# A change to a kernel

A Trainium2 kernel in raw Bass. Each change is traced through the code before it is run; then its result is given, and at the end why.

## The inputs

From the reference program:

~~~python
kernel_name = 'mk_decoder_preln_d1_seqx_r2_3ebc81'
~~~

The reference program's inputs, by name, type and shape:

~~~text
x: float32 [4, 2048, 512]
ctx_1024: float32 [4, 77, 512]
L0_attn_log_dt: float32 [64]
L0_attn_log_Lambda_real: float32 [64]
L0_attn_Lambda_imag: float32 [64]
L0_attn_V: complex64 [64, 64]
L0_attn_Vinv: complex64 [64, 64]
L0_xattn_Wq: float32 [512, 512]
L0_xattn_Wk: float32 [512, 512]
L0_xattn_Wv: float32 [512, 512]
L0_xattn_Wo: float32 [512, 512]
L0_ffn_W_exp: float32 [512, 2048]
L0_ffn_b_exp: float32 [2048]
L0_ffn_up_weights: float32 [11, 1024, 2, 2]
L0_ffn_up_bias: float32 [2048]
L0_ffn_down_weights: float32 [11, 1024, 2, 2]
L0_ffn_W_con: float32 [2048, 512]
L0_ffn_b_con: float32 [512]
L0_ffn_down_bias: float32 [512]
~~~

## The kernel

This version passes the check below. Parts that the changes do not touch are left out, as marked.

~~~python
import concourse.bass as bass
from concourse import mybir
from contextlib import ExitStack
import math
def decoder_layer(nc, x, ctxT, log_dt, log_re, lam_im, vt, vinv, wqT, wkT, wvT, woT, wexpT, bexp, upbias,
                  lo_up, lo_dn, hi_up, hi_dn, wcon, bcon, dbias, ident_in, out):
    F32, F32R, I32 = mybir.dt.float32, mybir.dt.float32r, mybir.dt.int32
    ALU = mybir.AluOpType
    ACT = mybir.ActivationFunctionType
    AX = mybir.AxisListType
    P = 128
    NB, S, D = x.shape
    HS = vt.shape[0]
    L = ctxT.shape[2] // x.shape[0]
    HID = wexpT.shape[0]
    NH = 16
    HD = D // NH
    KC = D // P
# ... lines 19 to 28 left out
    MC = HID // P
# ... lines 30 to 32 left out
    GT = 512
    LG = P // MC
    XS = 5
    STAGES = 8
    T = GT // P
    NG = NB * S // GT
# ... lines 39 to 58 left out
    v_d = nc.dram_tensor("v_scratch", [2, NB * L, D], F32).ap()
    wl_d = nc.dram_tensor("wlow_scratch", [HID, D], F32).ap()
    wh_d = nc.dram_tensor("whigh_scratch", [HID, D], F32).ap()
    wu_d = nc.dram_tensor("wu_scratch", [MC, P, D], F32).ap()
    wd_d = nc.dram_tensor("wd_scratch", [MC, P, D], F32).ap()
    b_d = [nc.dram_tensor(n, [4, D], F32).ap() for n in ("blow_scratch", "bhigh_scratch")]
# ... lines 65 to 82 left out
    ident = keep.put("ident", [P, P], F32)
# ... lines 84 to 121 left out
    while len(stage_at) < STAGES:
        stage_at.append(r1.at)
        r1.at += 4 * D
    stage = [nc.alloc_sbuf_tensor_at(f"stage{i}", [P, D], F32, offset=at) for i, at in enumerate(stage_at)]
# ... lines 126 to 171 left out
    qh = r2.put("qh", [P, KC, GT], F32R)
    ql = r2.put("ql", [P, KC, GT], F32R)
# ... lines 174 to 211 left out
    xth, xtl = [t for _, t in sorted(xth, key=lambda v: v[0])], [t for _, t in sorted(xtl, key=lambda v: v[0])]
    U = nc.alloc_sbuf_tensor_at("U", [P, 4, GT], F32, offset=after_keep + 4 * T * D)
    before = spots[-1] + 8 * GT
# ... lines 215 to 230 left out
    G = [[nc.alloc_sbuf_tensor_at(f"G{q}_{c}", [P, GT], F32, offset=places[4 * c + q]) for c in range(HC)] for q in range(4)]
# ... lines 232 to 235 left out
    with ExitStack() as ctx:
        def sem(name):
            return ctx.enter_context(nc.semaphore(name))
        ps = ctx.enter_context(nc.psum_tensor("ps", [P, 8, 512], F32))
# ... lines 240 to 251 left out
        kv_pe, kv_hi, kv_lo = sem("kv_pe"), sem("kv_hi"), sem("kv_lo")
        kt_stored, v_stored = sem("kt_stored"), sem("v_stored")
        lo_step, tup_ready, tdn_ready = sem("lo_step"), sem("tup_ready"), sem("tdn_ready")
        bits_step, mq_ready = sem("bits_step"), sem("mq_ready")
        piece_pe, piece_act = sem("piece_pe"), sem("piece_act")
        stage_out = [sem(f"stage_out{i}") for i in range(STAGES)]
        x_loaded, x1_stored = [sem(f"x_loaded{i}") for i in range(XS)], sem("x1_stored")
        ln_step, ln_var, ln_pow, ln_ready = sem("ln_step"), sem("ln_var"), sem("ln_pow"), sem("ln_ready")
        half_ready, xn1_ready = sem("half_ready"), sem("xn1_ready")
        t1_done, hi1_done, lo1_done = sem("t1_done"), sem("hi1_done"), sem("lo1_done")
        s5_done, x1_ready = sem("s5_done"), sem("x1_ready")
        x1_loaded, x2_stored = sem("x1_loaded"), sem("x2_stored")
        wq_loaded, wq_hi, wq_lo = sem("wq_loaded"), sem("wq_hi"), sem("wq_lo")
        wo_loaded, wo_hi, wo_lo = sem("wo_loaded"), sem("wo_hi"), sem("wo_lo")
        k_zero, v_zero, k_loaded, v_loaded = sem("k_zero"), sem("v_zero"), sem("k_loaded"), sem("v_loaded")
        p_zero = sem("p_zero")
# ... lines 268 to 273 stand in the diff
        wc_loaded, wc_step, wc_ready = sem("wc_loaded"), sem("wc_step"), sem("wc_ready")
        wc_hi, wc_lo, wc_stored = sem("wc_hi"), sem("wc_lo"), sem("wc_stored")
        ob_loaded, ob_ready, out_stored = sem("ob_loaded"), sem("ob_ready"), sem("out_stored")
        x2_loaded = [sem(f"x2_loaded{i}") for i in range(2)]
        w_loaded = [sem(f"w_loaded{i}") for i in range(RING)]
        xn3_ready, x3_pe, x3_raw, x3_mix = sem("xn3_ready"), sem("x3_pe"), sem("x3_raw"), sem("x3_mix")
        x3_hi, x3_lo = sem("x3_hi"), sem("x3_lo")
        unit_done, first_copied, up_sum, gelu_done = sem("unit_done"), sem("first_copied"), sem("up_sum"), sem("gelu_done")
        mix_done, t1_mixed, t4_half, t4_mixed = sem("mix_done"), sem("t1_mixed"), sem("t4_half"), sem("t4_mixed")
        g_hi, g_lo = sem("g_hi"), sem("g_lo")
        xr_loaded, xr_ready, dn_sum, x_added, x_last = sem("xr_loaded"), sem("xr_ready"), sem("dn_sum"), sem("x_added"), sem("x_last")
        x_pre, last_half = sem("x_pre"), sem("last_half")
        LN_STEPS = 4
        HB = 2
        P_SLOT = {2: 0, 3: 4, 0: 14, 1: 21}
        O_SLOT = {2: 3, 3: 7, 0: 18, 1: 20}
        X_SLOT = (9, 11, 17, 19)
        V_SLOT = (8, 10, 12, 13)
        Q_SLOT = 24
        FIRST_X, FIRST_Q = (8, 10, 11, 12), (17, 20, 24, 27)
        x_slot = lambda g, c: X_SLOT[c] if g else FIRST_X[c]
        q_slot = lambda g, o: Q_SLOT + o if g else FIRST_Q[o]
        SLOTS, HI_SLOTS = 28, 24
# ... lines 297 to 299 left out
        hi_slot = lambda g, n: n - sum(o_slot(g, t) < n for t in range(T)) if g else n - 4
        used_slots = set()
        for g in range(NG + 2):
            for t in range(T):
                late = t > 1
                if 0 <= g - late < NG:
                    used_slots.update(SLOTS * g + p_slot(g, t) + q for q in range(3))
                if 0 <= g - 1 - late < NG:
                    used_slots.add(SLOTS * g + o_slot(g, t))
                if 0 <= g - 1 < NG:
                    used_slots.add(SLOTS * g + v_slot(g, t))
                if g + 1 < NG:
                    used_slots.update((SLOTS * g + x_slot(g, t), SLOTS * g + q_slot(g, t)))
# ... lines 313 to 352 left out
        class Slots:
# ... lines 354 to 357 left out
            def done(self, ins, n):
                ins.then_inc(self.s, n - self.last)
                self.last = n
# ... lines 361 to 372 left out
        assert [(h, c) for h, _, _, c, _ in pieces] == [(0, 0), (1, 0), (1, 1), (2, 1), (3, 1), (3, 2), (3, 2)]
        def split3(pe, bank, parts, first=True, last=True, go_on=False):
# ... lines 375 to 381 left out
        LU, BL, DH, UH, BH, DL = 0, MC, MC + 4, 2 * MC + 4, 3 * MC + 4, 3 * MC + 8
        YG_AT, XG_AT, YD_AT = 3, 6, 10
        PIECES = 4 * MC + 8
        PER_GROUP = [0, 0, 6, 6, 5, 5, 5, 5, 5, 5, 5, 5, 5, 5, 5, 5]
        assert sum(PER_GROUP) == PIECES and len(PER_GROUP) == NG
        VALUES_AT = (0, 2), (1, 0), (1, 2)
        stage_turns = lambda n, i: 16 * ((n - i + STAGES - 1) // STAGES)
# ... lines 389 to 398 left out
        def _(sp):
# ... lines 400 to 406 left out
            sp.dma_start(ident[:, :], ident_in).then_inc(ident_loaded, 16)
# ... lines 408 to 432 left out
                sp.wait_ge(kv_lo, KC + VT)
                for hl, t in ((0, vsh), (1, vsl)):
                    full = NB * L // P
                    sp.dma_start(v_d[hl, 0:full * P].rearrange("(i p) n -> p i n", p=P), raw(t[:, 0:full, :])).then_inc(v_stored, 16)
                    sp.dma_start(v_d[hl, full * P:], raw(t[0:v_rows[full], full, :])).then_inc(v_stored, 16)
                sp.dma_start(hw[0][:, :, :, :, :, :], by_row(hi_up)).then_inc(hw_loaded[0], 16)
            def load_k(b):
                for hl, t in ((0, kh), (1, kl)):
                    sp.dma_start(raw(t[:, b % 2, :, 0:L]), kt_d[hl, :, :, b * L:(b + 1) * L]).then_inc(k_loaded, 16)
            def load_v(b):
                for hl, t in ((0, vh), (1, vl)):
                    for h, r, n, c, at in pieces:
                        to = V_AT[c] + h * HD
                        src = v_d[hl, b * L + r:b * L + r + n, :].rearrange("k (f n) -> k f n", f=KC)
                        sp.dma_start(raw(t[at:at + n, :, to:to + HD]),
                                     src[:, :, h * HD:(h + 1) * HD]).then_inc(v_loaded, 16)
# ... lines 449 to 469 stand in the diff
            def bias_rows(n):
                if n == DH + 3:
                    staged(DH)
                    sp.dma_start(bg[:, :], b_d[0].rearrange("a (q j) -> (a q) j", j=MC)).then_inc(bg_loaded, 16)
                elif n == DL + 3:
                    staged(DL)
                    sp.dma_start(ubs[:, :], b_d[1].rearrange("a (q p) -> p (a q)", p=P), allow_slow_non_contiguous=True).then_inc(ubs_loaded, 16)
            def quarter(g):
                if YG_AT <= g < YG_AT + 4:
                    q = g - YG_AT
                    sp.wait_ge(piece_pe, LU + 4 * q + 4)
                    w = wcon.rearrange("(p j) n -> p j n", j=MC)
                    sp.dma_start(yg[:, 4 * q:4 * q + 4, :], w[:, 4 * q:4 * q + 4, :]).then_inc(yg_loaded[q], 16)
                if XG_AT <= g < XG_AT + 4:
                    q = g - XG_AT
                    staged(BL)
                    sp.wait_ge(v_stored, 64)
                    by_group = wl_d.rearrange("(p j) n -> p j n", j=MC)
                    sp.dma_start(xg[:, 4 * q:4 * q + 4, :], by_group[:, 4 * q:4 * q + 4, :]).then_inc(xg_loaded[q], 16)
                if YD_AT <= g < YD_AT + 4:
                    q = g - YD_AT
                    staged(UH)
                    sp.wait_ge(piece_pe, UH + 4 * q + 4)
                    by_chunk = wh_d.rearrange("(c p) n -> p c n", p=P)
                    sp.dma_start(yd[:, 4 * q:4 * q + 4, :], by_chunk[:, 4 * q:4 * q + 4, :]).then_inc(yd_loaded[q], 16)
# ... lines 495 to 501 stand in the diff
                    if c == 0:
                        quarter(g)
                    if c == 1:
                        if g:
                            stored(sp, x1_stored, g - 1)
                        if g and g + 4 < NG:
                            load_x(g + 4)
                        n = g - (NG - 3)
                        if n in (0, 1):
                            after(sp, x1_loaded, n * 16)
                            sp.dma_start(x1[:, n, :, :], x1_ld[n]).then_inc(x1_loaded, 16)
                sp.wait_ge(x1_ready, KC * g + KC)
                sp.dma_start(x1_st[g], xa[:, xslot(g), :, :]).then_inc(x1_stored, 16)
                if g == NG - 3:
                    sp.wait_ge(k_zero, 1)
                    load_k(0)
                if g == 11:
                    sp.wait_ge(piece_pe, UH)
# ... lines 520 to 528 left out
            def store_x2(g):
                sp.wait_ge(dve_slot, SLOTS * g + o_slot(g, 3) + 1)
# ... lines 531 to 536 left out
            def load_wc(n):
                for i, out in enumerate(stage_out):
                    sp.wait_ge(out, stage_turns(PIECES, i))
                after(sp, wc_stored, 32 * n)
                d, c = (wu_d, n) if n < HC else (wd_d, n - HC)
# ... lines 542 to 557 left out
            for g in range(2, NG - 2):
# ... lines 559 to 562 left out
                if b and g % GB == 0:
# ... lines 564 to 566 left out
                    sp.wait_ge(pe_slot, SLOTS * g + V_SLOT[-1] + 1)
# ... lines 568 to 580 left out
            sp.wait_ge(pe_slot, SLOTS * (NG - 1))
# ... lines 582 to 588 left out
            sp.wait_ge(pe_slot, SLOTS * NG + V_SLOT[-1] + 1)
# ... lines 590 to 626 left out
        def _(pool):
# ... lines 628 to 630 left out
            def low_paths(w, up, loaded, ready, stages=range(1, LOS)):
                pool.wait_ge(loaded, 16)
                for s in stages:
# ... lines 634 to 641 left out
                    ins = nc.gpsimd.tensor_tensor(new, new, old, ALU.mult)
# ... lines 643 to 705 left out
            for g in range(NG - 1):
# ... lines 707 to 725 left out
                if g == NG - 3:
                    pool.wait_ge(piece_pe, DL)
# ... lines 728 to 740 left out
            def norm(g, has):
                if not has(0):
                    return
                if has(1):
                    rsqrt(NG + 1 + g, xn2_ready, g + 1)
                if g == 0:
                    for i, out in enumerate(stage_out):
                        pool.wait_ge(out, stage_turns(PIECES, i))
# ... lines 749 to 795 left out
        def _(act):
            A = nc.scalar.activation
            col = lambda k: sm[:, k:k + 1]
            act.wait_ge(s5_dve, 1)
            A(col(13), col(12), ACT.Sin)
            A(col(14), col(12), ACT.Sin, scale=0.5).then_inc(s5_act, 1)
            def apply_tile(xs, xn, t):
                return A(xn[:, t, :], xs[:, t, :], ACT.Identity, bias=nmr[:, t:t + 1], scale=rstd[:, t:t + 1])
# ... lines 804 to 807 left out
            def apply1(g, tiles=range(T)):
                act.wait_ge(ln_ready, g + 1)
                after(act, t1_done, KC * g)
                for t in tiles:
                    pairs = xn1[:, t // 2 * 2 * D:(t // 2 + 1) * 2 * D].rearrange("p (b t n) -> p t b n", t=2, n=HS)
                    A(pairs[:, t % 2], xa[:, xslot(g), t, :].rearrange("p (b n) -> p b n", n=HS), ACT.Identity,
                      bias=nmr[:, t:t + 1], scale=rstd[:, t:t + 1]).then_inc(xn1_ready, 1)
            def hi1_piece(g, c):
                act.wait_ge(t1_done, KC * g + c + 1)
                A(xt1h[:, g % 2, c, :], ps[:, c, :], ACT.Copy).then_inc(hi1_done, 1)
# ... lines 818 to 820 left out
            def key_hi(f):
                act.wait_ge(kv_pe, f + 1)
                A(kth[:, f, :], ps[:, 4 + f, 0:NB * L], ACT.Copy).then_inc(kv_hi, 1)
            def value_hi(k):
                act.wait_ge(kv_pe, KC + k + 1)
                A(vsh[0:v_rows[k], k, :], ps[0:v_rows[k], 6 + k % 2, :], ACT.Copy).then_inc(kv_hi, 1)
            act.wait_ge(r_zero, 1)
            for k in range(NB):
                if k > 1:
                    apply1(0, range(2 * k - 4, 2 * k - 2))
                act.wait_ge(s5_pe, k + 1)
                if k < NB - 1:
                    act.wait_ge(s5_dve, 4 + k)
                for h in range(min(2, NB - k)):
                    half = slice(h * HS, (h + 1) * HS)
                    hi = A(rh[half, (k + h) * HS:(k + h + 1) * HS], ps[half, k, 0:HS], ACT.Copy, scale=2.0)
                hi.then_inc(r_hi, 1)
            for c in range(KC):
                hi1_piece(0, c)
            key_hi(0)
            key_hi(1)
# ... lines 842 to 848 stand in the diff
                rows = 1 if BL <= n < DH or BH <= n < DL else P
                ins = A(stage[n % STAGES][0:rows, :], bank[0:rows], ACT.Copy)
                ins.then_inc(piece_act, 1)
            def apply2(g):
                act.wait_ge(ln_ready, NG + g + 1)
                apply(x1[:, g % 4], xn2, xn2_ready)
            def hi_pre(out, n):
                act.wait_ge(pre_pe, n + 1)
                A(out, ps[:, n % KC, :], ACT.Copy).then_inc(pre_hi, 1)
            for g in range(NG):
                for c in range(KC):
                    for d in {0: (0, 1), 1: (2, 3)}.get(c, ()):
                        if g + 1 < NG:
                            hi1_piece(g + 1, d)
                    if c > 1 and g + 2 < NG:
                        apply1(g + 2, range(2 * c - 4, 2 * c - 2))
                    if (g, c) in VALUES_AT:
                        value_hi(VALUES_AT.index((g, c)))
                    if g == 2 and c == 0:
                        act.wait_ge(tup_ready, 1)
                        act.wait_ge(tdn_ready, 1)
                    if g == NG - 2 and c == 1:
                        act.wait_ge(wq_loaded, 16)
                        act.wait_ge(x1_stored, 16 * (NG - 4))
                        A(wqh[:, :, :], wq_raw[:, :, :], ACT.Copy, scale=SCALE).then_inc(wq_hi, 1)
                    if g == NG - 1 and c == 2:
                        apply2(0)
                    for n in pieces_at(g, c):
                        piece_back(n)
# ... lines 878 to 883 stand in the diff
                    apply2(1)
            def apply3(g, a=0, b=T):
                act.wait_ge(ln_ready, 2 * NG + g + 1)
                xs = X[:, g % 2 * T:(g % 2 + 1) * T]
                for t in range(a, b):
                    ins = apply_tile(xs, xs, t)
                if b == T:
                    ins.then_inc(xn3_ready, 1)
            def raw_x(p, i, bank, to=None):
                act.wait_ge(x3_pe, 8 * p + i + 1)
                if p:
                    act.wait_ge(t1_mixed, HC * (p - 1) + i + 1)
                to = i if to is None else to
                A(rawx[:, to // 2, to % 2, :], ps[:, bank, :], ACT.Copy).then_inc(x3_raw, 1)
            def hi_x3(p, o):
                act.wait_ge(x3_raw, 8 * p + (8 if p or o not in (B11, B21) else 4))
                after(act, x3_mix, 4 * p + MIX_BEFORE[o])
                A(xth[o][:, :, :], rawx[:, X_SOURCE[o]], ACT.Copy).then_inc(x3_hi, 1)
            def high_weights(n):
                act.wait_ge(wc_ready, n + 1)
                A(wc_h[:, :, :], wc_s[:, :, :], ACT.Copy).then_inc(wc_hi, 1)
            def load_table(func):
                act.wait_ge(half_ready, 1)
                A(unused[:, :], mhalf[:, 0:1], func)
            load_table(ACT.Exp)
            his = Slots(act_hi, HI_SLOTS)
            def attn_act(g, has):
                his.start()
                def hi(out, n):
                    act.wait_ge(pe_slot, SLOTS * g + n + 1)
                    bank = ps[:, 4 + n % 4, :]
                    if len(out.shape) == 3:
                        bank = bank[0:out.shape[0]].rearrange("p (j n) -> p j n", j=4)
                    his.done(A(out, bank, ACT.Copy), hi_slot(g, n))
                def hi_p(t, d, qs=range(3)):
                    if has(d):
                        for q in qs:
                            part = (pth[:, 0:KC], pth[:, KC:2 * KC], pt2[0:KT])[q]
                            hi(part[:, :, t * P:(t + 1) * P], p_slot(g, t) + q)
                def hi_x(c):
                    if has(1):
                        hi(xt2h[:, c, :], x_slot(g, c))
                def hi_v(f):
# ... lines 927 to 933 stand in the diff
                        act.wait_ge(top_ready, T * g + t + 1)
                        for h in range(HB, HPC):
                            for f in range(KC):
                                at, j = h * KC + f, f * HPC + h
                                e = A(es[t % 2][:, f, h * L:(h + 1) * L], ps[:, h, f * LP:f * LP + L], ACT.Exp,
                                      bias=rmax[:, t % 2, at:at + 1], accum_out=rsum[:, t % 2, j:j + 1])
                        e.then_inc(exp_ps, 1)
                        act.wait_ge(e_ready, T * g + t + 1)
                        e = es[t % 2][:, :, 0:HB * L]
                        A(e, e, ACT.Exp).then_inc(exp_done, 1)
                if g == 0:
                    exp(0)
                    for c in range(KC):
                        hi_x(c)
                    exp(1)
                    act.wait_ge(upb_ready, 1)
                    for i, out in enumerate(stage_out):
                        act.wait_ge(out, stage_turns(PIECES, i))
# ... lines 952 to 962 left out
                if g == 1:
                    act.wait_ge(wo_loaded, 16)
                    A(woh[:, :, :], wo_raw[:, :, :], ACT.Copy).then_inc(wo_hi, 1)
# ... lines 966 to 972 left out
                if has(1):
# ... lines 974 to 980 left out
                if g == 1:
                    high_weights(0)
                if g == NG:
                    apply3(1, 0, 2)
                exp(1)
                hi_v(1)
                hi_x(1)
                if g == NG:
                    apply3(1, 2, T)
                hi_v(2)
                hi_v(3)
                if g == NG:
                    hi_x3(0, B21)
                    for i in range(4, 8):
                        raw_x(0, i, i - 4, FIRST_TURN[i])
                    load_table(ACT.Gelu)
                    for o in FIRST_ORDER[2:]:
# ... lines 998 to 1004 stand in the diff
                hi_p(1, 0)
# ... lines 1006 to 1013 stand in the diff
                    act.wait_ge(x2_stored, 16 * NG)
                dst = G[q][c][:, :]
                A(dst, dst if src is None else src, ACT.Gelu, bias=up_b[:, chunk:chunk + 1]).then_inc(gelu_done, 1)
            def hi_g(p, e):
                o, c = divmod(e, HC)
                if o in (B11, B21, B22):
                    act.wait_ge(gelu_done, gelued(p, c, {B11: GELU_11, B21: GELU_21, B22: GELU_22}[o]))
                    src = G[{B11: Q11, B21: Q21, B22: Q22}[o]][c][:, :]
                elif o in (T2, T3):
                    act.wait_ge(mix_done, mixed(p, c, o))
                    src = G[Q12][c][:, :] if o == T3 else rawx[:, c // 2, c % 2, :]
                else:
                    act.wait_ge(t1_mixed if o == T1 else t4_mixed, HC * p + c + 1)
                    src = G[Q11 if o == T1 else Q21][c][:, :]
                if e >= GR:
                    act.wait_ge(unit_done, dn_unit(p, e - GR))
                elif p:
                    act.wait_ge(unit_done, unit(p, -1))
                A(gh[e % GR][:, :], src, ACT.Copy).then_inc(g_hi, 1)
            for p in range(NP):
                more = p < NP - 1
                for c in range(HC):
# ... lines 1036 to 1038 left out
                    elif c:
# ... lines 1040 to 1042 left out
                    A(U[:, 2 - 2 * (c % 2)], ps[:, 4 * (c % 2) + UP_BANK[A11], :], ACT.Copy).then_inc(first_copied, 1)
# ... lines 1044 to 1056 left out
                for e in range(GR, UNITS):
# ... lines 1058 to 1060 left out
                    if e == HC - 1 + GR:
                        act.wait_ge(unit_done, dn_unit(p, HC - 1))
                        act.wait_ge(up_sum, summed(p, HC - 1, SUM_12))
                        A(U[:, 0:2], ps[:, DN_BANK[A11]:DN_BANK[A11] + 2, :], ACT.Copy).then_inc(first_copied, 1)
# ... lines 1065 to 1070 left out
        def _(dve):
# ... lines 1072 to 1138 left out
            def bit_masks():
                dve.wait_ge(ident_loaded, 16)
                V.tensor_reduce(same[:, :], ident[:, :].rearrange("p (c l) -> p l c", l=LG), AX.X, ALU.add)
                for b in range(HIS):
                    cols = ident[:, :].rearrange("p (a v r) -> p v a r", v=2, r=LG << b)
# ... lines 1144 to 1146 left out
            sub = lambda o, a, b: V.tensor_tensor(o, a, b.bitcast(F32), ALU.subtract)
            def key_lo(f):
                dve.wait_ge(kv_hi, f + 1)
                sub(ktl[:, f, :], ps[:, 4 + f, 0:NB * L], kth[:, f, :]).then_inc(kv_lo, 1)
            def value_lo(k):
                dve.wait_ge(kv_hi, KC + k + 1)
                n = v_rows[k]
                sub(vsl[0:n, k, :], ps[0:n, 6 + k % 2, :], vsh[0:n, k, :]).then_inc(kv_lo, 1)
# ... lines 1155 to 1168 left out
            def lo1_piece(g, c):
                dve.wait_ge(hi1_done, KC * g + c + 1)
                sub(xt1l[:, g % 2, c, :], ps[:, c, :], xt1h[:, g % 2, c, :]).then_inc(lo1_done, 1)
# ... lines 1172 to 1185 left out
            def lo_pre(out, hi, n):
                dve.wait_ge(pre_hi, n + 1)
                sub(out, ps[:, n % KC, :], hi).then_inc(pre_lo, 1)
            for g in range(NG):
# ... lines 1190 to 1193 left out
                elif g == NG - 2:
# ... lines 1195 to 1235 left out
            def low_weights(n, part):
                dve.wait_ge(wc_hi, n + 1)
                ops = slice(0, 4) if part == 0 else slice(4, PROD)
                sub(wc_s[:, ops], wc_s[:, ops], wc_h[:, ops]).then_inc(wc_lo, 1)
            def mix_x(p, i):
# ... lines 1241 to 1249 left out
                elif i == 2:
# ... lines 1251 to 1253 left out
            def lo_x3(p, o):
                dve.wait_ge(x3_hi, x_split(p, o))
                sub(xtl[o][:, :, :], rawx[:, X_SOURCE[o]], xth[o][:, :, :]).then_inc(x3_lo, 1)
            los = Slots(dve_slot, SLOTS)
            def attn_dve(g, has):
                los.start()
                def lo(out, hi, n):
                    dve.wait_ge(act_hi, HI_SLOTS * g + hi_slot(g, n) + 1)
                    bank = ps[:, 4 + n % 4, :]
                    if len(out.shape) == 3:
                        bank = bank[0:out.shape[0]].rearrange("p (j n) -> p j n", j=4)
                    los.done(sub(out, bank, hi), n)
                def lo_p(t, d):
                    if has(d):
                        for q, part, high in ((0, ptl[:, 0:KC], pth[:, 0:KC]), (1, ptl[:, KC:2 * KC], pth[:, KC:2 * KC]),
                                              (2, pt2[KB:KB + KT], pt2[0:KT])):
                            tok = slice(t * P, (t + 1) * P)
                            lo(part[:, :, tok], high[:, :, tok], p_slot(g, t) + q)
                def lo_x(c):
                    if has(1):
                        lo(xt2l[:, c, :], xt2h[:, c, :], x_slot(g, c))
                def lo_v(f):
# ... lines 1276 to 1282 stand in the diff
                        dve.wait_ge(pe_slot, SLOTS * g + o_slot(g, t) + 1)
                        xs = x1[:, (g + d + 4) % 4, t, :]
                        los.done(V.tensor_tensor(xs, xs, ps[:, 4 + o_slot(g, t) % 4, :], ALU.add), o_slot(g, t))
                def shift(t):
                    if not has(0):
                        return
                    n = T * g + t
                    sc = ps[:, 0:HPC, 0:KC * LP].rearrange("p h (f k) -> p h f k", k=LP)[:, :, :, 0:L]
                    mx = rmax[:, t % 2, :].rearrange("p (h f) -> p h f", f=KC)
                    dve.wait_ge(s_done, n + 1)
                    V.tensor_reduce(mx[:, HB:], sc[:, HB:], AX.X, ALU.max, negate=True).then_inc(top_ready, 1)
                    V.tensor_reduce(mx[:, 0:HB], sc[:, 0:HB], AX.X, ALU.max).then_inc(max_step, 1)
                    dve.wait_ge(max_step, n + 1)
                    V.tensor_tensor(es[t % 2][:, :, 0:HB * L].rearrange("p f (h k) -> p h f k", k=L), sc[:, 0:HB],
                                    mx[:, 0:HB].unsqueeze(3).broadcast_to([P, HB, KC, L]), ALU.subtract).then_inc(e_ready, 1)
                def sums(t):
                    if not has(0):
                        return
                    n = T * g + t
                    dve.wait_ge(exp_done, n + 1)
                    V.tensor_reduce(rsum[:, t % 2, :].rearrange("p (f h) -> p f h", f=KC)[:, :, 0:HB],
                                    es[t % 2][:, :, 0:HB * L].rearrange("p f (h k) -> p f h k", k=L), AX.X, ALU.add).then_inc(sum_step, 1)
                    dve.wait_ge(sum_step, n + 1)
                    dve.wait_ge(exp_ps, n + 1)
                    V.reciprocal(rinv[:, t % 2, :], rsum[:, t % 2, :]).then_inc(rinv_ready, 1)
                if g == 0:
                    shift(0)
                    sums(0)
                    lo_x(0)
                    shift(1)
# ... lines 1313 to 1334 stand in the diff
                if has(1) and g > 1:
                    moments2(g + 1)
                residual(2, -2)
                if g == NG:
                    low_weights(g - 1, 0)
                    low_weights(g - 1, 1)
                if g == NG + 1:
                    mix_x(0, 3)
                    lo_x3(0, T1)
                if g == 1:
                    moments2(2)
                lo_p(3, -1)
                if g == NG:
                    spread3(1)
                if g == NG - 1:
                    spread3(0)
# ... lines 1351 to 1359 left out
                shift(1)
                lo_v(0)
                lo_x(0)
                if g == 1:
                    dve.wait_ge(wo_hi, 1)
                    sub(wol[:, :, :], wo_raw[:, :, :], woh[:, :, :]).then_inc(wo_lo, 1)
# ... lines 1366 to 1375 left out
                if g == 1:
                    low_weights(0, 0)
                    low_weights(0, 1)
                lo_p(0, 0)
                shift(2)
# ... lines 1381 to 1387 left out
                    lo_x3(0, T2)
                sums(2)
                if g == NG - 1:
                    shift(3)
                    lo_p(1, 0)
                    residual(1, -1)
                    sums(3)
                    return
                lo_x(3)
                residual(1, -1)
                if g == NG:
                    mix_x(0, 2)
                lo_p(1, 0)
                shift(3)
                if g == 1:
                    mix_weights(g)
# ... lines 1404 to 1418 stand in the diff
            def lo_g(p, e):
                o, c = divmod(e, HC)
                src = {B11: G[Q11], B21: G[Q21], B22: G[Q22], T3: G[Q12], T1: G[Q11], T4: G[Q21]}
                src = rawx[:, c // 2, c % 2, :] if o == T2 else src[o][c][:, :]
                dve.wait_ge(g_hi, split(p, e))
                sub(gl[e % GR][:, :], src, gh[e % GR][:, :]).then_inc(g_lo, 1)
            def last_adds(p):
                xs = X[:, T:2 * T, 0:HW]
                dve.wait_ge(xr_ready, 2 * p + 2)
                add(xs, xs, U[:, 0:2].rearrange("p a (t n) -> p (a t) n", n=HW)).then_inc(x_pre, 1)
                dve.wait_ge(x_pre, 1)
                for h in range(2):
                    if h == 0:
                        dve.wait_ge(last_half, 1)
                    else:
                        dve.wait_ge(unit_done, unit(p, 2 * UNITS - 1))
                    xs = X[:, T + 2 * h:T + 2 * h + 2, 0:HW]
                    add(xs, xs, ps[:, DN_BANK[S4] + h, :].rearrange("p (t n) -> p t n", n=HW)).then_inc(x_last, 1)
            def dn_add(p, i):
# ... lines 1438 to 1447 left out
                elif i == DN_U3:
                    dve.wait_ge(dn_sum, dn_summed(p, DN_U2))
                    ins = add(u3, two(DN_BANK[S3]), u2)
                elif i == DN_22:
                    dve.wait_ge(dn_sum, dn_summed(p, DN_U3))
                    ins = add(u3, two(DN_BANK[S1]), u3)
                elif i == DN_11:
# ... lines 1455 to 1459 left out
                elif i == DN_21:
# ... lines 1461 to 1551 left out
        def _(pe):
# ... lines 1553 to 1568 left out
            def warm_up(n):
                for _ in range(n):
# ... lines 1571 to 1591 left out
            def t1(g):
                for h in range(2):
                    pe.wait_ge(xn1_ready, T * g + 2 * h + 2)
                    for b in range(2 * KC):
                        c, at = b // 2, (2 * (b % 2) + h) * P
                        if h == 0 and b % 2 == 0 and (not isinstance(g, int) or g):
                            pe.wait_ge(lo1_done, KC * g + c - 3)
                        mm = pe.transpose(ps[:, c, at:at + P], xn1[:, (h * 2 * KC + b) * P:(h * 2 * KC + b + 1) * P], ident[:, :])
                        if h == 1 and b % 2 == 1:
                            mm.then_inc(t1_done, 1)
            def out1(g, c):
                n = KC * g + c
                after(pe, x1_ready, max(n - 1, 0))
                pe.wait_ge(lo1_done, n + 1)
# ... lines 1606 to 1614 left out
            def piece(n):
                after(pe, piece_act, max(n - 1, 0))
                bank = ps[:, 6 + n % 2, :]
                if n < BL:
                    c = n - LU
# ... lines 1620 to 1625 left out
                elif n < DH:
                    if n == BL:
                        pe.wait_ge(bias_loaded, 32)
                    for i in range(4):
                        c = 4 * (n - BL) + i
                        mm = pe.matmul(bank[0:1, i * P:(i + 1) * P], be[:, c:c + 1], tup[:, c * P:(c + 1) * P], start=True, stop=True)
                elif n < UH:
                    j = n - DH
# ... lines 1634 to 1638 left out
                elif n < BH:
                    j = n - UH
# ... lines 1641 to 1647 left out
                elif n < DL:
                    if n == BH:
                        pe.wait_ge(bg_loaded, 16)
                    for i in range(4):
                        j = 4 * (n - BH) + i
                        mm = pe.matmul(bank[0:1, i * P:(i + 1) * P], bg[:, j:j + 1], mq[0][:, j, :], start=True, stop=True)
                else:
                    c = n - DL
# ... lines 1656 to 1661 left out
            def turn2(bank, c):
                for t in range(T):
                    mm = pe.transpose(bank[:, t * P:(t + 1) * P], xn2[:, t, c * P:(c + 1) * P], ident[:, :])
# ... lines 1665 to 1667 left out
                return split3(pe, bank, [(wqh[:, k, cols], wql[:, k, cols], xt2h[:, k, :], xt2l[:, k, :]) for k in range(KC)])
            pe.wait_ge(ident_loaded, 16)
            pe.wait_ge(r_lo, NB)
            t1(0)
            keys(0, 2 * KC)
            for g in range(NG):
                if g and g + 1 < NG:
                    t1(g + 1)
                for c in range(KC):
                    if g == 0:
                        if c in (1, 2):
                            keys((c + 1) * KC, (c + 2) * KC)
                        if c == 2:
                            t1(1)
                        else:
                            pe.wait_ge(kv_lo, min(c + 1, 2))
# ... lines 1684 to 1691 stand in the diff
                        piece(n)
                    out1(g, c)
            pe.wait_ge(wq_lo, 1)
            pe.wait_ge(pre_lo, KC)
            for o in range(KC):
                query(ps[:, o, :], o).then_inc(pre_pe, 1)
            pe.wait_ge(x1_ready, KC * NG)
            pe.wait_ge(piece_act, PIECES)
            def turn3(p, i, bank):
                pe.wait_ge(xn3_ready, 2 * p + (2 if p else 1 + i // 2 % 2))
                grp, f = i // 2 % 2, i // 4 * 2 + i % 2
                for t in range(T):
                    mm = pe.transpose(ps[:, bank, t * P:(t + 1) * P], X[:, grp * T + t, f * P:(f + 1) * P], ident[:, :])
                mm.then_inc(x3_pe, 1)
            slots = Slots(pe_slot, SLOTS)
            def attn_pe(g, has):
                slots.start()
                def bank(n):
                    last = SLOTS * g + n - 4
                    while last >= 0 and last not in used_slots:
                        last -= 4
                    last = max(last, -1)
                    after(pe, dve_slot, last + 1)
                    return ps[:, 4 + n % 4, :]
                def scores(t):
                    if not has(0):
                        return
# ... lines 1719 to 1727 stand in the diff
                    b = (g // GB) % 2
                    q_hi, q_lo = (qh, ql) if g else (woh, wol)
                    for f in range(KC):
                        cols = slice(f * LP, (f + 1) * LP)
                        for i, (q, k) in enumerate(((q_hi, kh), (q_hi, kl), (q_lo, kh))):
                            for h in range(HPC):
                                at = slice(h * HD, (h + 1) * HD)
                                mm = pe.matmul(ps[:, h, cols], q[at, f, tok], k[at, b, f, :], start=(i == 0), stop=(i == 2))
                    mm.then_inc(s_done, 1)
                def turn_p(t, d):
                    if not has(d):
                        return
                    pe.wait_ge(p_ready, T * g + T * d + t + 1)
                    for q in range(3):
                        b = bank(p_slot(g, t) + q)
                        for j in range(4):
                            keys = es[t % 2][:, j, q * P:min(q * P + P, CKP)]
                            mm = pe.transpose(b[0:keys.shape[1], j * P:(j + 1) * P], keys, ident[:, :])
                        slots.done(mm, p_slot(g, t) + q)
                def turn_x(c):
                    if not has(1):
# ... lines 1749 to 1751 left out
                    slots.done(turn2(bank(x_slot(g, c)), c), x_slot(g, c))
                def values(f):
                    if not has(-1):
                        return
                    if f == 0:
                        pe.wait_ge(dve_slot, SLOTS * g + P_SLOT[3] + 3)
# ... lines 1758 to 1765 left out
                    slots.done(mm, v_slot(g, f))
                def project(t, d):
                    if not has(d):
                        return
                    if t == 0:
                        pe.wait_ge(dve_slot, SLOTS * g + V_SLOT[-1] + 1)
                        pe.wait_ge(wo_lo, 1)
                    tok = slice(t * P, (t + 1) * P)
                    slots.done(split3(pe, bank(o_slot(g, t)), [(aoh[:, f, tok], aol[:, f, tok], woh[:, f, :], wol[:, f, :])
                                                               for f in range(KC)]), o_slot(g, t))
                def turn_q(os):
                    if has(1):
                        pe.wait_ge(dve_slot, SLOTS * g + x_slot(g, 3) + 1)
                        for o in os:
                            slots.done(query(bank(q_slot(g, o)), o), q_slot(g, o))
                def keep_clock(b, n):
# ... lines 1782 to 1787 stand in the diff
                    keep_clock(5, 4)
                    scores(1)
                    turn_x(KC - 1)
                    keep_clock(5, 8)
                    turn_p(0, 0)
                    scores(2)
                    turn_q(range(2))
                    turn_p(1, 0)
                    scores(3)
                    turn_q(range(2, KC))
                    return
                turn_p(2, -1)
                scores(0)
                project(2, -2)
                turn_p(3, -1)
                project(3, -2)
# ... lines 1804 to 1808 left out
                if g == 1:
                    keep_clock(7, 7)
# ... lines 1811 to 1842 left out
            def up(p, c, j):
# ... lines 1844 to 1848 left out
                elif j == A22:
                    pe.wait_ge(up_sum, summed(p, c, SUM_U3))
                elif j == S4:
                    pe.wait_ge(up_sum, summed(p, c, SUM_22))
                elif c >= 2:
# ... lines 1854 to 1857 left out
                elif p == 0:
                    if c == 0:
                        pe.wait_ge(x3_raw, 8)
                    else:
                        pe.wait_ge(dve_slot, SLOTS * (NG + 1) + o_slot(NG + 1, 3) + 1)
                elif c == 0:
                    pe.wait_ge(dn_sum, dn_summed(p - 1, DN_11 if j in (A11, S2) else DN_12))
                elif j in (A11, S2):
# ... lines 1866 to 1871 left out
            def down(p, e):
                j, c = divmod(e, HC)
                wh, wl = weights(p, UNITS + e)
                if c == 0:
# ... lines 1876 to 1878 left out
                    elif j == S2:
                        pe.wait_ge(up_sum, summed(p, HC - 2, SUM_12))
                    elif j == S3:
                        pe.wait_ge(gelu_done, gelued(p, HC - 1, GELU_11))
                    elif j == A12:
                        pe.wait_ge(first_copied, copied(p, HC))
                    elif j == S1:
                        pe.wait_ge(dn_sum, dn_summed(p, DN_U2))
                    elif j == A22:
# ... lines 1888 to 1974 left out
~~~

## The check

Each version is built for the chip and then run in the instruction-level simulator with its race detector on. The run must end, and the outputs must be finite and agree with the reference within bounds. A version can fail by a data race, a semaphore race, a deadlock, NaN or inf, wrong values, a read of memory that it has not written, or a refusal by the build. The simulator fills memory that was never written with NaN and refuses most reads of bytes that still belong to an earlier tile.

## Change 1, to the kernel above

~~~diff
--- before.py
+++ after.py
@@ -268,6 +268,7 @@
         xn2_ready = sem("xn2_ready")
         pre_pe, pre_hi, pre_lo = sem("pre_pe"), sem("pre_hi"), sem("pre_lo")
         pe_slot, act_hi, dve_slot = sem("pe_slot"), sem("act_hi"), sem("dve_slot")
+        q_tile_hi, q_tile_lo = sem("q_tile_hi"), sem("q_tile_lo")
         s_done, top_ready, max_step, e_ready = sem("s_done"), sem("top_ready"), sem("max_step"), sem("e_ready")
         exp_ps, exp_done = sem("exp_ps"), sem("exp_done")
         sum_step, rinv_ready, p_ready = sem("sum_step"), sem("rinv_ready"), sem("p_ready")
@@ -449,21 +450,6 @@
             def load_x1(g):
                 sp.wait_ge(x1_loaded, g * 16)
                 sp.dma_start(x1[:, g % 4, :, :], x1_ld[g]).then_inc(x1_loaded, 16)
-            def piece_out(n):
-                sp.wait_ge(piece_act, n + 1)
-                src, out = stage[n % STAGES], stage_out[n % STAGES]
-                if n < BL:
-                    sp.dma_start(wl_d[P * (n - LU):P * (n - LU + 1)], src[:, :]).then_inc(out, 16)
-                elif n < DH:
-                    sp.dma_start(b_d[0][n - BL:n - BL + 1], src[0:1, :]).then_inc(out, 16)
-                elif n < UH:
-                    sp.dma_start(wh_d.rearrange("(p j) n -> j p n", j=MC)[n - DH], src[:, :]).then_inc(out, 16)
-                elif n < BH:
-                    sp.dma_start(wu_d[n - UH], src[:, :]).then_inc(out, 16)
-                elif n < DL:
-                    sp.dma_start(b_d[1][n - BH:n - BH + 1], src[0:1, :]).then_inc(out, 16)
-                else:
-                    sp.dma_start(wd_d.rearrange("j (c l) n -> c l j n", c=MC)[n - DL], src[:, :]).then_inc(out, 16)
             def staged(n):
                 for i, out in enumerate(stage_out):
                     sp.wait_ge(out, stage_turns(n, i))
@@ -495,7 +481,6 @@
             for g in range(NG):
                 for c in range(KC):
                     for n in pieces_at(g, c):
-                        piece_out(n)
                         bias_rows(n)
                     if g == 2 and c == 0:
                         store_v()
@@ -842,7 +827,24 @@
             apply1(1)
             key_hi(2)
             key_hi(3)
+            def piece_out(n):
+                act.wait_ge(piece_act, n + 1)
+                src, out = stage[n % STAGES], stage_out[n % STAGES]
+                if n < BL:
+                    act.dma_start(wl_d[P * (n - LU):P * (n - LU + 1)], src[:, :]).then_inc(out, 16)
+                elif n < DH:
+                    act.dma_start(b_d[0][n - BL:n - BL + 1], src[0:1, :]).then_inc(out, 16)
+                elif n < UH:
+                    act.dma_start(wh_d.rearrange("(p j) n -> j p n", j=MC)[n - DH], src[:, :]).then_inc(out, 16)
+                elif n < BH:
+                    act.dma_start(wu_d[n - UH], src[:, :]).then_inc(out, 16)
+                elif n < DL:
+                    act.dma_start(b_d[1][n - BH:n - BH + 1], src[0:1, :]).then_inc(out, 16)
+                else:
+                    act.dma_start(wd_d.rearrange("j (c l) n -> c l j n", c=MC)[n - DL], src[:, :]).then_inc(out, 16)
             def piece_back(n):
+                if n:
+                    piece_out(n - 1)
                 act.wait_ge(piece_pe, n + 1)
                 bank = ps[:, 6 + n % 2, :]
                 after(act, stage_out[n % STAGES], 16 * (n // STAGES))
@@ -878,6 +880,7 @@
                     if g == NG - 1 and c == 2:
                         for o in range(KC):
                             hi_pre(xt2h[:, o, :], o)
+            piece_out(PIECES - 1)
             for c in range(KC):
                 hi_pre(woh[:, c, :], KC + c)
                 if c == 1:
@@ -927,7 +930,12 @@
                     if has(-1):
                         hi(aoh[:, f, :], v_slot(g, f))
                 def hi_q(o):
-                    if has(1):
+                    if has(1) and g and o == KC - 1:
+                        n = q_slot(g, o)
+                        act.wait_ge(pe_slot, SLOTS * g + n + 1)
+                        A(qh[:, o, 0:P], ps[:, 4 + n % 4, 0:P], ACT.Copy).then_inc(q_tile_hi, 1)
+                        his.done(A(qh[:, o, P:], ps[:, 4 + n % 4, P:], ACT.Copy), hi_slot(g, n))
+                    elif has(1):
                         hi(qh[:, o, :], q_slot(g, o))
                 def exp(t):
                     if has(0):
@@ -998,7 +1006,7 @@
                         hi_x3(0, o)
                 hi_p(0, 0)
                 hi_x(2)
-                if 2 <= g < NG:
+                if NG - 2 <= g < NG:
                     high_weights(g)
                 exp(2)
                 hi_x(3)
@@ -1006,8 +1014,8 @@
                 exp(3)
                 for o in range(KC):
                     hi_q(o)
-                    if g == 1 and o == 0:
-                        high_weights(1)
+                    if 1 <= g < NG - 2 and o == 0:
+                        high_weights(g)
             attn_loop(act, attn_act)
             def gelu(p, c, q, i, chunk, src=None):
                 if p == 0 and c == HC - 2 and i == 0:
@@ -1276,7 +1284,13 @@
                     if has(-1):
                         lo(aol[:, f, :], aoh[:, f, :], v_slot(g, f))
                 def lo_q(o):
-                    if has(1):
+                    if has(1) and g and o == KC - 1:
+                        n = q_slot(g, o)
+                        dve.wait_ge(q_tile_hi, g)
+                        sub(ql[:, o, 0:P], ps[:, 4 + n % 4, 0:P], qh[:, o, 0:P]).then_inc(q_tile_lo, 1)
+                        dve.wait_ge(act_hi, HI_SLOTS * g + hi_slot(g, n) + 1)
+                        los.done(sub(ql[:, o, P:], ps[:, 4 + n % 4, P:], qh[:, o, P:]), n)
+                    elif has(1):
                         lo(ql[:, o, :], qh[:, o, :], q_slot(g, o))
                 def residual(t, d):
                     if has(d):
@@ -1313,22 +1327,22 @@
                     for c in range(1, KC):
                         lo_x(c)
                     sums(1)
-                    shift(2)
                     for i, out in enumerate(stage_out):
                         dve.wait_ge(out, stage_turns(PIECES, i))
                     dve.wait_ge(p_zero, 1)
                     lo_p(0, 0)
+                    shift(2)
                     lo_q(0)
                     spread2(2, range(0, 2))
                     lo_q(1)
                     sums(2)
+                    lo_p(1, 0)
                     shift(3)
-                    lo_p(1, 0)
                     spread2(2, range(2, T))
                     sums(3)
                     lo_q(2)
+                    lo_q(3)
                     mix_weights(0)
-                    lo_q(3)
                     return
                 lo_p(2, -1)
                 shift(0)
@@ -1404,15 +1418,19 @@
                 if has(2) and g > 1:
                     spread2(g + 2, range(0, 3))
                 lo_q(0)
-                if 0 <= g < NG - 1:
+                if g == NG - 2:
                     low_weights(g, 0)
                 sums(3)
-                if 0 <= g < NG - 1:
+                if g == NG - 2:
                     low_weights(g, 1)
                 lo_q(1)
+                if g < NG - 2:
+                    low_weights(g, 0)
                 if has(2):
                     spread2(g + 2, range(3 if g > 1 else 0, T))
                 lo_q(2)
+                if g < NG - 2:
+                    low_weights(g, 1)
                 lo_q(3)
             attn_loop(dve, attn_dve)
             add = lambda o, a, b: V.tensor_tensor(o, a, b, ALU.add)
@@ -1684,8 +1702,10 @@
                     if (g, c) in VALUES_AT:
                         values_in(VALUES_AT.index((g, c)))
                     if g == NG - 1 and c == KC - 1:
+                        pe.wait_ge(lo1_done, KC * NG)
+                        for _ in range(14):
+                            pe.matmul(ps[:, 0, 0:P], ident[:, :], ident[:, :], start=True, stop=True)
                         pe.wait_ge(xn2_ready, 1)
-                        pe.wait_ge(lo1_done, KC * NG)
                         for k in range(KC):
                             turn2(ps[:, k, :], k).then_inc(pre_pe, 1)
                     for n in pieces_at(g, c):
@@ -1719,9 +1739,14 @@
                     if t == 0:
                         if isinstance(g, int) and g == 0:
                             pe.wait_ge(pre_lo, 2 * KC)
+                        elif g == 1:
+                            pe.wait_ge(dve_slot, SLOTS)
                         else:
-                            pe.wait_ge(dve_slot, SLOTS * g)
+                            pe.wait_ge(dve_slot, SLOTS * (g - 1) + q_slot(g - 1, KC - 2) + 1)
+                            pe.wait_ge(q_tile_lo, g - 1)
                         pe.wait_ge(k_loaded, (g // GB + 1) * 32)
+                    if t == 1 and g > 1:
+                        pe.wait_ge(dve_slot, SLOTS * g)
                     after(pe, e_ready, T * g + t)
                     after(pe, exp_ps, T * g + t)
                     tok = slice(t * P, (t + 1) * P)
@@ -1782,6 +1807,7 @@
                     for _ in range(n):
                         pe.matmul(ps[:, b, 0:P], ident[:, :], ident[:, :], start=True, stop=True)
                 if g == 0:
+                    keep_clock(5, 14)
                     scores(0)
                     for c in range(KC - 1):
                         turn_x(c)
~~~

### Trace

1. The hunks, in order.
- Semaphores `q_tile_hi` and `q_tile_lo` are added.
- `piece_out` leaves SP. SP keeps `bias_rows(n)` and `quarter(g)`.
- ACT gains `piece_out`. It is called for n-1 inside `piece_back(n)`, and once for `PIECES - 1` after the loop. It touches `stage`, `stage_out`, `wl_d`, `b_d`, `wh_d`, `wu_d`, `wd_d`.
- ACT `hi_q(3)` for g>=1 becomes two copies of one bank, columns 0:128 and 128:512.
- ACT `high_weights(g)` for g=2..13 moves after `hi_q(0)`.
- DVE `lo_q(3)` is split the same way.
- DVE group 0 is reordered, and `low_weights` moves for g<14.
- PE gets 14 dummy matmuls on bank 0 at g=15, and the `lo1_done` wait moves ahead of them.
- PE `scores(0)` waits for less, and `scores(1)` takes the full wait.
- PE gets `keep_clock(5, 14)` at the start of attention group 0.

2. Constants. `sum(PER_GROUP)` = 12+60 = 72 = `4 * MC + 8`, so MC=16. Then BL=16, DH=20, UH=36, BH=52, DL=56. NG=16, SLOTS=28.

3. Stage ring with the late `piece_out`.
- `piece_back(0)` issues no DMA and writes stage 0. `piece_back(1)` issues the DMA of piece 0 after `piece_act` >= 1.
- `piece_back(8)` first issues piece 7, then waits `stage_out[0]` >= 16. Piece 0's DMA was issued seven calls earlier, so the wait can be met.
- `piece_back(71)` issues piece 70 and waits `stage_out[7]` >= 128, that is pieces 7..63, all issued.
- `piece_out(71)` follows the loop and waits `piece_act` >= 72, which ACT's own copies give.
- The DMA reads `stage` only after the copy's completion increment, so ACT's queue order is not relied on. Each `stage_out[i]` has one DMA in flight, which the Trainium skill's DMA page asks for.

4. Does SP wait for a piece that ACT holds back?
- `bias_rows(23)` runs `staged(20)`, so it needs piece 19, which `piece_back(20)` issues. Groups 2 and 3 have pieces 0..11, group 4 has 12..16, group 5 has 17..21. PE does not need `bg_loaded` before piece 52.
- `bias_rows(59)` needs piece 55, issued at `piece_back(56)`.
- `quarter(6)` needs piece 15; 22 pieces precede group 6. `quarter(10)` needs piece 35; 42 precede group 10. No cycle.
- Later, SP, Pool, DVE and ACT wait for all 72. `piece_out(71)` is issued before ACT enters `attn_act`, so each wait can be met.

5. What did SP lose with `sp.wait_ge(piece_act, n + 1)`?
- DRAM readers still go through `staged`, or through the `stage_out` waits in `load_wc`.
- The x1 loads at g=13 come after `x1_ready` >= 52. PE's `out1(12, 3)` follows pieces up to 56 and feeds it. `load_k(0)` has `k_zero`.
- `store_v` waits `kv_lo`, then loads `hw[0]`. Whether `hw[0]`, `bg` or `x1` shares bytes with a low-path buffer is in the left-out allocations, so this point stays open.

6. Bank 0 dummies at (15, 3).
- `lo1_done` >= 64 means DVE's last `lo1_piece` has read banks 0..3, and each waited on `hi1_done`, so ACT has finished too. ACT feeds 64 from its group 14, so no stall arises.
- The following `turn2` writes the same bank on PE, in order.
- ACT's `hi_pre` at c==2 waits for PE at c==3. PE needs only `xn2_ready`, which `apply2(0)` gives earlier in ACT's order, plus `out1(15, 2)`.

7. `keep_clock(5, 14)`: `x1_ready` >= 64 frees the `out1` results, and `piece_act` >= 72 frees banks 6 and 7. The pre-queries use `n % KC`, banks 0..3. Bank 5 is free, and slot 17 is its first later slot.

8. Group 0 on DVE.
- Slots are now 8, 10, 11, 12, 14..16, 17, 20, 21..23, 24, 27. They increase, so `n - self.last` stays positive.
- PE issues `turn_p(0, 0)` before `scores(2)`, and `turn_p(1, 0)` before `scores(3)`.
- `bank(21)` needs slot 17, `bank(22)` slot 14, `bank(23)` slot 15. All of these precede `lo_p(1, 0)`.
- If ACT ran `exp(3)` before `hi_p(1, 0)` the new order would lock. ACT's group-0 tail is left out. The general group prints `hi_p(1, 0)` before `exp(3)`.

9. Weights.
- For g=2..13 ACT runs `hi_q(0)`, `high_weights(g)`, `hi_q(1)`. DVE runs `lo_q(0)`, `sums(3)`, `lo_q(1)`, `low_weights(g, 0)`, and part 1 after `lo_q(2)`. Every `wc_hi` waited for is ahead on ACT.
- g=1 has the same ACT placement as before. g=14 keeps the old places. g=15 is served on DVE at g==NG. Each n is done once.

10. Counts for the q tile.
- `has(1) and g` holds for g=1..14. `q_tile_hi` is g after group g, matching `dve.wait_ge(q_tile_hi, g)`.
- `scores(0)` at g=2 waits `dve_slot` >= 28+27 = 55 and `q_tile_lo` >= 1. At g=15 it waits 419 and 14. Both can be met.
- It reads only columns 0:128 of `qh` and `ql`. `lo_q(0..2)` and the first `sub` wrote those of `ql`, and the `sub` waited for ACT's copy into `qh`.
- ACT and DVE write 128:512 meanwhile, which is disjoint. `scores(1)` waits 28g.

11. PE between the two waits.
- `turn_p(2, -1)` uses slots 28g..28g+2, banks 4, 5, 6, with their `bank()` waits. `scores(0)` writes banks 0..3 behind `e_ready` and `exp_ps`.
- `project(2, -2)` uses slot 28g+3, bank 7. `bank()` finds last = 28g-1 and waits `dve_slot` >= 28g, which comes after both halves of `lo_q(3)`.
- WAR on `qh`: `turn_q` comes after `scores(3)` on PE, and its increment gates ACT.

12. Bank 7 itself.
- After the first copy ACT raises `q_tile_hi` and starts reading `ps[:, 7, P:]`. DVE may then read `ps[:, 7, 0:P]`. Nothing orders the two reads.
- The Trainium skill's PSUM page counts ACT against DVE reads of one bank and quadrant as a collision on silicon, disjoint columns included.
- The printed passing lines keep engines on separate banks: in `shift`, `top_ready` frees banks 2 and 3 while DVE works on 0 and 1.
- The bytes are disjoint and neither side writes, so ordinary race logic sees no conflict. Only a checker that treats a bank as a single resource would object. Which kind this simulator has is not settled by the printed lines.

13. Weighing. Semaphore counts, slot order and buffer reuse close everywhere they can be seen. The riskiest access is the read pair on bank 7. Its bytes are protected by `q_tile_hi` and by `bank()` for slot 28g+3, but not as a bank. A bank conflict report is the main alternative, followed by a lost SP ordering over hidden aliases. The forecast is a pass, held moderately.

Verdict before the run: it passes the check (chance of passing: 62 in 100).

### Result

The version failed with a data race.

~~~text
PsumBankConflict: PSUM bank conflict (core 0): DVE READ(ps) and the earlier Activation READ(ps) both use PSUM bank 7, partitions 0-31, and nothing orders them: the earlier instruction is Activation instruction #424 and engine DVE is only synchronized with Activation instructions through #423.
Prior Instruction I-3657 : ACT Activation out=[dt.float32r@qh_143_set+1664:[[2048, 128], [1, 384]]] in=[dt.float32@ps_set+3712:[[4096, 128], [1, 384]], 0, 1, 0] func=ActivationFunctionType.Copy  update:S[act_hi]++1
Current Instruction I-8514 : DVE TensorTensor wait:S[q_tile_hi]>=1 out=[dt.float32r@ql_144_set+1536:[[2048, 128], [1, 128]]] in=[dt.float32@ps_set+3584:[[4096, 128], [1, 128]], dt.float32@qh_143_set+1536:[[2048, 128], [1, 128]]] op=AluOpType.subtract  update:S[q_tile_lo]++1
~~~

## Trying a fix

Step 12 found this pair. At g=1, DVE's `sub` for `q_tile_lo` reads bank 7 behind `q_tile_hi`, ACT's #423; #424 is the `P:` copy that raises `act_hi`. That `sub` needs the `act_hi` wait before it, while `q_tile_lo` still goes early to `scores(0)`.

~~~diff
--- before.py
+++ after.py
@@ -1288,6 +1288,6 @@
                         n = q_slot(g, o)
                         dve.wait_ge(q_tile_hi, g)
+                        dve.wait_ge(act_hi, HI_SLOTS * g + hi_slot(g, n) + 1)
                         sub(ql[:, o, 0:P], ps[:, 4 + n % 4, 0:P], qh[:, o, 0:P]).then_inc(q_tile_lo, 1)
-                        dve.wait_ge(act_hi, HI_SLOTS * g + hi_slot(g, n) + 1)
                         los.done(sub(ql[:, o, P:], ps[:, 4 + n % 4, P:], qh[:, o, P:]), n)
                     elif has(1):
~~~

With the `act_hi` wait first, both ACT reads of bank 7 are complete before either DVE read. ACT's second copy waits for nothing from DVE's `sub`, so no cycle arises, and all counts stay the same. `q_tile_lo` still precedes the last slot increment. The remaining risk is a fault hidden behind this one: the moved `high_weights` and `low_weights` for g=2..13 against left-out SP stores and loads of the combined weights. That keeps the chance below certainty. Chance of passing: 77 in 100.

The patched version passed the check.

The pass confirms that ordering both bank 7 reads of ACT before DVE's first `sub` removes the conflict and closes no cycle; the patched version was not run on a chip. It is a cure. It gives up the head start of DVE's first `sub` on ACT's second copy, so `q_tile_hi` now adds no order of its own. `q_tile_lo` still lets `scores(0)` start before DVE's second `sub`.

## Why change 1 failed

The rule that decides the case is that two engines' accesses to one PSUM bank and quadrant must be ordered, reads included. It comes from the Trainium skill's PSUM page. Before the change, the `hi`/`lo` pair protected these lines: ACT read the whole bank in one copy, and DVE waited for its `act_hi`.

A chip would be harmed whenever the two reads overlap: the page measured ScalarE-read against VectorE-read as `PSUM_COLLISION`, status 1004, with mostly wrong data read.

The trace in hindsight. Step 12 found the exact pair, the bank and the PSUM rule, then discounted them: "ordinary race logic sees no conflict. Only a checker that treats a bank as a single resource would object." It left the kind of checker unsettled, although the PSUM page covers reads against reads on disjoint columns. Step 13 then ranked an unordered pair below a pass, although `dve.wait_ge(q_tile_hi, g)` left it unordered in each of groups 1 to 14.

Step 10 was right that 128:512 is disjoint in `qh` and `ql`, but that says nothing about the PSUM source.

Step 11 closed the reuse of `qh` with "`turn_q` comes after `scores(3)` on PE". For g of 1 and above that order stands in left-out lines, so the reason given was not shown. The conclusion still holds by printed lines: ACT's `exp(3)` and DVE's `shift(3)` come before `hi_q` and `lo_q`, and both depend on the `s_done` of `scores(3)`, the first through `top_ready`.

The patched version's pass showed no second fault.

To carry over. When a PSUM evacuation is split so that a second engine starts after the first part, check that the first engine's remaining accesses to that bank, in the quadrants that the second engine touches, are also ordered against the second's. Disjoint columns and read-only access do not excuse an unordered pair.
